# A change to a kernel

A Trainium2 kernel in raw Bass. Each change is traced through the code before it is run; then its result is given, and at the end why.

## The kernel

This version passes the check below. Parts that the changes do not touch are left out, as marked.

~~~python
from contextlib import ExitStack
import concourse.bass as bass
from concourse import mybir
ALU = mybir.AluOpType
# ... lines 5 to 10 stand in the diff
U = 8
R = 16
BANKS = 8
D = 256
FAR = 1e30
class Phase:
    def __init__(self, nc, name):
        self.nc, self.name, self.sems, self.ctx = nc, name, [], ExitStack()
    def sb(self, name, shape, dt=F32):
        return self.ctx.enter_context(self.nc.sbuf_tensor(f"{self.name}_{name}", shape, dt))
    def ps(self, name, shape, dt=F32):
        return self.ctx.enter_context(self.nc.psum_tensor(f"{self.name}_{name}", shape, dt))
    def sem(self, name):
        self.sems.append(self.nc.alloc_semaphore(f"{self.name}_{name}"))
        return self.sems[-1]
    def sem_per_slot(self, name, n=U):
        return [self.sem(f"{name}{j}") for j in range(n)]
    def close(self):
        self.nc.clear_and_free_semaphores(self.sems)
        self.nc.all_engine_barrier()
        self.ctx.close()
def peeled(engine, count, body):
    body(0, True)
    if count > 1:
        with engine.Fori(1, count) as i:
            body(i, False)
class Chain:
    def __init__(self, engine, sem):
        self.engine, self.sem, self.n = engine, sem, 0
    def __call__(self, instruction):
        self.n += 1
        instruction.then_inc(self.sem, 1)
        self.engine.wait_ge(self.sem, self.n)
def columns(t, c, n=1):
    return t[:, bass.ds(c, n)]
def constants(nc, k):
    ph = Phase(nc, "const")
    ramp_i = ph.sb("ramp_i", [P, k.TC], I32)
    filled, s_done = ph.sem("filled"), ph.sem("done")
    with nc.Block() as block:
        @block.gpsimd
        def _(pool):
            nc.gpsimd.memset(k.ones[:], 1.0).then_inc(filled, 1)
            nc.gpsimd.iota(ramp_i[:], pattern=[[1, k.TC]], base=0, channel_multiplier=0).then_inc(filled, 1)
            pool.wait_ge(filled, 2)
            nc.gpsimd.affine_select(out=k.ident[:], in_=k.ones[:], compare_op=ALU.is_equal, fill=0.0, base=0,
                                    pattern=[[-1, P]], channel_multiplier=1).then_inc(s_done, 1)
            nc.gpsimd.affine_select(out=k.before[:], in_=k.ones[:], compare_op=ALU.is_gt, fill=0.0, base=0,
                                    pattern=[[1, P]], channel_multiplier=-1).then_inc(s_done, 1)
        @block.vector
        def _(dve):
# ... lines 62 to 68 stand in the diff
    ph = Phase(nc, "load")
    E, TC, B = k.E, k.TC, k.TC // P
    raw_i = [ph.sb(f"raw_i{n}", [P, B, P], I32) for n in range(2)]
    raw = [ph.sb(f"raw{n}", [P, B, P]) for n in range(3)]
    pair = ph.sb("pair", [P, B, P, 2])
    row_form = ph.sb("row_form", [P, B, P, 5])
    prev_i, prev = ph.sb("prev_i", [P, B], I32), ph.sb("prev", [P, B])
    falls, most = ph.sb("falls", [P, B, P]), ph.sb("most", [P, 1])
    any_fall = ph.sb("any_fall", [1, 1])
    p_falls = ph.ps("p_falls", [P, 512])
    part = [ph.sb(f"part{n}", [P, B, P]) for n in range(2)]
    turned = [ph.ps(f"turned{n}", [P, B * P]) for n in range(5)]
    preset, landed, cast, turn, s_done = (ph.sem(n) for n in ("preset", "landed", "cast", "turn", "done"))
    step, summed, rows_made, rows_put = (ph.sem(n) for n in ("step", "summed", "rows_made", "rows_put"))
    full, rest = E // P, E % P
    def runs():
        for b in range(B):
            n = min(P, full - b * P)
            if n > 0:
                yield slice(0, n), b, slice(0, P), b * P * P, n, P
        if rest:
            yield slice(full % P, full % P + 1), full // P, slice(0, rest), full * P, 1, rest
    def before_runs():
        for b in range(B):
            lo, hi = max(1, b * P), min((b + 1) * P, -(-E // P))
            if hi > lo:
                yield slice(lo - b * P, hi - b * P), b, lo, hi
    n_landed = 64 * len(list(runs())) + 16 * len(list(before_runs()))
    with nc.Block() as block:
        @block.gpsimd
        def _(pool):
            nc.gpsimd.iota(prev_i[:], pattern=[[P * P, B]], base=-1, channel_multiplier=P).then_inc(preset, 1)
            for t in raw_i:
                nc.gpsimd.iota(t[:], pattern=[[P * P, B], [1, P]], base=0, channel_multiplier=P).then_inc(preset, 1)
        @block.sync
        def _(sp):
            sp.wait_ge(preset, 5)
            for at_rows, b, cols, at, n, w in runs():
                for field, t in ((a["src"], raw_i[0]), (a["dst"], raw_i[1]), (a["edge_weight"], raw[2])):
                    sp.dma_start(t[at_rows, b, cols], field[at:at + n * w].rearrange("(n w) -> n w", w=w)).then_inc(landed, 16)
                sp.dma_start(pair[at_rows, b, cols, :].rearrange("n w c -> n (w c)"),
                             a["edge_attr_2"][at:at + n * w, :].rearrange("(n w) c -> n (w c)", w=w)).then_inc(landed, 16)
            for at_rows, b, lo, hi in before_runs():
                sp.dma_start(prev_i[at_rows, b:b + 1],
                             a["dst"][(lo - 1) * P:(hi - 1) * P].rearrange("(n w) -> n w", w=P)[:, P - 1:P],
                             allow_slow_non_contiguous=True).then_inc(landed, 16)
            sp.wait_ge(rows_made, 5)
            for b in range(B):
                n = min(P, k.NT - b * P)
                sp.dma_start(rows[b * P * P:(b * P + n) * P, :].rearrange("(a p) f -> a (p f)", p=P),
                             row_form[0:n, b, :, :].rearrange("a p f -> a (p f)")).then_inc(rows_put, 16)
            sp.wait_ge(rows_put, 16 * B)
        @block.vector
        def _(dve):
            nc.vector.memset(raw[2][:], 0.0).then_inc(preset, 1)
            nc.vector.memset(pair[:], 0.0).then_inc(preset, 1)
            dve.wait_ge(landed, n_landed)
            for n in range(2):
                nc.vector.tensor_copy(raw[n][:], raw_i[n][:]).then_inc(cast, 1)
            for n in range(2):
                nc.vector.tensor_copy(part[n][:], pair[:, :, :, n]).then_inc(cast, 1)
            dve.wait_ge(cast, 4)
            for n, t in enumerate([raw[0], raw[1], raw[2], part[0], part[1]]):
                nc.vector.tensor_copy(row_form[:, :, :, n], t[:]).then_inc(rows_made, 1)
            chain = Chain(dve, step)
            chain(nc.vector.tensor_copy(prev[:], prev_i[:]))
            chain(nc.vector.tensor_tensor(falls[:, :, 0], prev[:], raw[1][:, :, 0], ALU.is_gt))
            chain(nc.vector.tensor_tensor(falls[:, :, 1:P], raw[1][:, :, 0:P - 1], raw[1][:, :, 1:P], ALU.is_gt))
            chain(nc.vector.tensor_reduce(most[:], falls[:].rearrange("p b q -> p (b q)"), AX.X, ALU.max))
            dve.wait_ge(summed, 1)
            chain(nc.vector.tensor_scalar(any_fall[:], p_falls[0:1, 0:1], 0.5, None, ALU.is_gt))
            chain(nc.vector.tensor_copy(k.unsorted[:], any_fall[:]))
            for n in range(5):
                dve.wait_ge(turn, n + 1)
                nc.vector.tensor_copy(k.fields[:, :, n], turned[n][:]).then_inc(s_done, 1)
# ... lines 144 to 154 left out
def rank_phase(nc, k, name, key, payload, width, target, only_if):
    ph = Phase(nc, name)
    NI, NT, NTH = k.NT // U, k.NT, k.NT
    key_i, part_i = ph.sb("key_i", [P, k.TC], I32), ph.sb("part_i", [P, k.TC], I32)
    high, low = ph.sb("high", [P, k.TC]), ph.sb("low", [P, k.TC])
    at_high = [ph.sb(f"at_high{n}", [P, NTH], BF16) for n in range(U)]
    at_low = [ph.sb(f"at_low{n}", [P, P], BF16) for n in range(U)]
# ... lines 162 to 164 left out
    starts = [ph.sb(f"starts{n}", [P, NTH]) for n in range(2)]
    counts, below, upto, zeros = (ph.sb(n, [P, NTH]) for n in ("counts", "below", "upto", "zeros"))
    picked = [ph.sb(f"picked{n}", [P, NTH], BF16) for n in range(2)]
# ... lines 168 to 171 left out
    p_count = p_same[0][:, 0:NTH]
# ... lines 173 to 182 left out
    def hots(i, j, first, which, sem_low, sem_high, mm):
        t = i * U + j
        nc.vector.tensor_scalar(at_low[j][:], k.ramp[:, 0:P], columns(low, t), None, ALU.is_equal).then_inc(sem_low, 1)
        nc.vector.tensor_scalar(at_high[j][:], k.ramp[:, 0:NTH], columns(high, t), None, ALU.is_equal).then_inc(sem_high, 1)
    with nc.Block() as block:
        @block.vector
        def _(dve):
            with engaged(dve):
# ... lines 191 to 194 left out
                chain(nc.vector.tensor_copy(high[:], part_i[:]))
# ... lines 196 to 207 left out
                chain(nc.vector.tensor_copy(below[:], p_rank[0][:, 0:NTH]))
                chain(nc.vector.tensor_tensor_scan(upto[:], p_rank[1][:, 0:NTH], zeros[:], 0.0, ALU.add, ALU.add))
                chain(nc.vector.tensor_tensor(below[:], below[:], upto[:], ALU.add))
                chain(nc.vector.tensor_tensor(starts[0][:], below[:], p_rank[1][:, 0:NTH], ALU.subtract))
                dve.sem_inc(prefix, 1)
                def tiles(i, first):
# ... lines 214 to 220 left out
                    for j in range(U):
# ... lines 222 to 230 left out
                        nc.vector.tensor_tensor(starts[(j + 1) % 2][:], starts[j % 2][:], p_add[j % 2][:, 0:NTH],
# ... lines 232 to 238 left out
                        nc.vector.tensor_tensor_reduce(picked[j % 2][:], at_high[j][:], p_rank[j % 2][:, 0:NTH], 1.0, 0.0,
# ... lines 240 to 246 left out
        def _(pe):
            with engaged(pe):
                def histogram(i, first):
                    for j in range(U):
                        pe.wait_ge(hist_hot, (i * U + j + 1) * 2)
                        nc.tensor.matmul(p_count, at_low[j][:], at_high[j][:], start=first and j == 0, stop=False,
# ... lines 253 to 255 left out
                nc.tensor.matmul(p_rank[0][:, 0:NTH], k.before[:], counts[:], start=True, stop=True)
                nc.tensor.matmul(p_rank[1][:, 0:NTH], k.ones[:], counts[:], start=True, stop=True).then_inc(prefix_mm, 1)
                def tiles(i, first):
                    def head(j):
# ... lines 260 to 263 left out
                        nc.tensor.transpose(p_turn[j % 2][:, 0:P], at_low[j][:], k.ident_bf[:]).then_inc(turned, 1)
                    head(0)
                    for j in range(U):
# ... lines 267 to 279 left out
                        nc.tensor.matmul(p_add[j % 2][:, 0:NTH], at_low[j][:], at_high[j][:], start=True,
# ... lines 281 to 285 left out
                        nc.tensor.matmul(p_rank[j % 2][:, 0:NTH], low_t[j % 2][:], starts[j % 2][:], start=True, stop=False)
                        pe.wait_ge(masked, t + 1)
                        nc.tensor.matmul(p_rank[j % 2][:, 0:NTH], earlier[j % 2][:], at_high[j][:], start=False,
# ... lines 289 to 300 left out
                        nc.scalar.copy(low_tb[j % 2][:], p_turn[j % 2][:, 0:P]).then_inc(copied, 1)
                        nc.scalar.copy(low_t[j % 2][:], p_turn[j % 2][:, 0:P]).then_inc(copied, 1)
                        if not first:
                            act.wait_ge(stored[j], i * 16)
                        nc.scalar.copy(row[:, j, :], payload(t)).then_inc(row_ready, 1)
                peeled(act, NI, tiles)
        @block.gpsimd
        def _(pool):
            with engaged(pool):
                def tiles(i, first):
                    for j in range(U):
                        t = i * U + j
                        pool.wait_ge(index_ready, t + 1)
                        pool.sem_inc(turn_pool, 1)
                        pool.wait_ge(row_ready, t + 1)
                        pool.sem_inc(turn_pool, 1)
                        nc.gpsimd.indirect_dma_start(target, bass.IndirectOffsetOnAxis(rank_i[:, j:j + 1], 0), row[:, j, :],
                                                     None, bounds_check=k.NP - 1, oob_is_err=False).then_inc(stored[j], 16)
                peeled(pool, NI, tiles)
                for j in range(U):
                    pool.wait_ge(stored[j], NI * 16)
    ph.close()
def rank_sources(nc, k, pos_out, ends, score):
    ph = Phase(nc, "rank_src")
    NT, NTH, BLOCKS, FOUR, TWO = k.NT, k.NT, k.NT // U, 4, 2 * U
    key_i, part_i = ph.sb("key_i", [P, k.TC], I32), ph.sb("part_i", [P, k.TC], I32)
    high, low = ph.sb("high", [P, k.TC]), ph.sb("low", [P, k.TC])
    at_low = ph.sb("at_low", [P, NT, P], BF16)
    at_high = [ph.sb(f"at_high{n}", [P, NTH], BF16) for n in range(U)]
    low_t = [ph.sb(f"low_t{n}", [P, P]) for n in range(U)]
    low_tb = [ph.sb(f"low_tb{n}", [P, P], BF16) for n in range(FOUR)]
    earlier = [ph.sb(f"earlier{n}", [P, P], BF16) for n in range(FOUR)]
    starts = [ph.sb(f"starts{n}", [P, NTH]) for n in range(FOUR)]
    counts, below, upto, zeros = (ph.sb(n, [P, NTH]) for n in ("counts", "below", "upto", "zeros"))
    picked = [ph.sb(f"picked{n}", [P, NTH], BF16) for n in range(2)]
    rank_f = ph.sb("rank_f", [P, U])
    take_src, take_dst = ph.sb("take_src", [P, TWO], I32), ph.sb("take_dst", [P, TWO], I32)
    of_src, of_dst = ph.sb("of_src", [P, TWO, 2]), ph.sb("of_dst", [P, TWO, 2])
    p_run = ph.ps("run", [P, 512])
    p_turn = [ph.ps(f"turn{n}", [P, 1024], BF16) for n in range(2)]
    p_same = [ph.ps(f"same{n}", [P, 512]) for n in range(2)]
    p_rank = [ph.ps(f"rank{n}", [P, 512]) for n in range(2)]
    digits, hist_low, hist_high, hist_mm = ph.sem("digits"), ph.sem("hist_low"), ph.sem("hist_high"), ph.sem("hist_mm")
    prefix, prefix_mm, high_hot = ph.sem("prefix"), ph.sem("prefix_mm"), ph.sem("high_hot")
    turned, copied_b, copied, same, masked = (ph.sem(n) for n in ("turned", "copied_b", "copied", "same", "masked"))
    ranked, added, snapped, picked_n, rank_kept = (ph.sem(n) for n in ("ranked", "added", "snapped", "picked_n", "rank_kept"))
    indexed, scored, turn_pool = ph.sem("indexed"), ph.sem("scored"), ph.sem("turn_pool")
    got = ph.sem_per_slot("got", 2)
    def after(engine, sem, count):
        if not isinstance(count, int) or count > 0:
            engine.wait_ge(sem, count)
    def walk(engine, stages):
        deepest = max(lag for lag, _ in stages)
        def tile(i, j):
            for lag, stage in stages:
                t = i * U + j - lag
                if isinstance(t, int) and not 0 <= t < NT:
                    continue
                stage(t, (j - lag) % U)
        for c in range(2 * U):
            tile(c // U, c % U)
        with engine.Fori(2, BLOCKS) as i:
            for j in range(U):
                tile(i, j)
        for j in range(deepest):
            tile(BLOCKS, j)
    with nc.Block() as block:
        @block.vector
        def _(dve):
            chain = Chain(dve, digits)
            chain(nc.vector.memset(zeros[:], 0.0))
            chain(nc.vector.tensor_copy(key_i[:], k.fields[:, :, 0]))
            chain(nc.vector.tensor_scalar(part_i[:], key_i[:], 7, None, ALU.logical_shift_right))
            chain(nc.vector.tensor_copy(high[:], part_i[:]))
# ... lines 375 to 384 stand in the diff
                hot_high(t, j, hist_high)
            walk(dve, [(0, histogram)])
            dve.wait_ge(hist_mm, NT)
            chain(nc.vector.tensor_copy(counts[:], p_run[:, 0:NTH]))
            dve.wait_ge(prefix_mm, 1)
            chain(nc.vector.tensor_copy(below[:], p_rank[0][:, 0:NTH]))
            chain(nc.vector.tensor_tensor_scan(upto[:], p_rank[1][:, 0:NTH], zeros[:], 0.0, ALU.add, ALU.add))
            chain(nc.vector.tensor_tensor(below[:], below[:], upto[:], ALU.add))
            chain(nc.vector.tensor_tensor(p_run[:, 0:NTH], below[:], p_rank[1][:, 0:NTH], ALU.subtract))
            dve.sem_inc(prefix, 1)
            def head(t, j):
                after(dve, ranked, t - U + 1)
                after(dve, added, t - U + 1)
                after(dve, picked_n, t - U + 1)
                hot_high(t, j, high_hot)
            def before_in_tile(t, j):
                dve.wait_ge(same, t + 1)
                after(dve, ranked, t - FOUR + 1)
                nc.vector.tensor_tensor(earlier[j % FOUR][:], p_same[j % 2][:, 0:P], k.before[:],
                                        ALU.mult).then_inc(masked, 1)
            def pick(t, j):
                dve.wait_ge(ranked, t + 1)
                dve.wait_ge(high_hot, t + 1)
                after(dve, picked_n, t - 1)
                if j == 0 and not (isinstance(t, int) and t < U):
                    dve.wait_ge(rank_kept, t // U if isinstance(t, int) else (t >> 3))
                nc.vector.tensor_tensor_reduce(picked[j % 2][:], at_high[j][:], p_rank[j % 2][:, 0:NTH], 1.0, 0.0,
                                               ALU.mult, ALU.add, rank_f[:, j:j + 1]).then_inc(picked_n, 1)
                if j == U - 1:
                    dve.wait_ge(picked_n, t + 1)
                    nc.vector.tensor_copy(columns(pos_out, t - U + 1, U), rank_f[:]).then_inc(rank_kept, 1)
            walk(dve, [(0, head), (2, before_in_tile), (4, pick)])
        @block.tensor
        def _(pe):
            def histogram(t, j):
                pe.wait_ge(hist_low, t + 1)
                pe.wait_ge(hist_high, t + 1)
                nc.tensor.matmul(p_run[:, 0:NTH], at_low[:, bass.ds(t, 1), :].rearrange("p o f -> p (o f)"), at_high[j][:],
                                 start=isinstance(t, int) and t == 0, stop=False, skip_group_check=True).then_inc(hist_mm, 1)
            walk(pe, [(0, histogram)])
            pe.wait_ge(digits, 7)
            nc.tensor.matmul(p_rank[0][:, 0:NTH], k.before[:], counts[:], start=True, stop=True)
            nc.tensor.matmul(p_rank[1][:, 0:NTH], k.ones[:], counts[:], start=True, stop=True).then_inc(prefix_mm, 1)
            pe.wait_ge(prefix, 1)
            def add(t, j):
                pe.wait_ge(high_hot, t + 1)
                pe.wait_ge(snapped, t + 1)
                nc.tensor.matmul(p_run[:, 0:NTH], at_low[:, bass.ds(t, 1), :].rearrange("p o f -> p (o f)"), at_high[j][:],
                                 start=False, stop=False, skip_group_check=True).then_inc(added, 1)
            def turn(t, j):
                after(pe, copied, t - 1)
                nc.tensor.transpose(p_turn[j % 2][:, 0:P],
                                    at_low[:, bass.ds(t, 1), :].rearrange("p o f -> p (o f)"), k.ident_bf[:]).then_inc(turned, 1)
            def match(t, j):
                pe.wait_ge(copied_b, t + 1)
                after(pe, masked, t - 1)
                nc.tensor.matmul(p_same[j % 2][:, 0:P], low_tb[j % FOUR][:], low_tb[j % FOUR][:],
                                 start=True, stop=True, skip_group_check=True).then_inc(same, 1)
            def rank(t, j):
                pe.wait_ge(copied, t + 1)
                pe.wait_ge(snapped, t + 1)
                after(pe, picked_n, t - 1)
                nc.tensor.matmul(p_rank[j % 2][:, 0:NTH], low_t[j][:], starts[j % FOUR][:], start=True, stop=False)
                pe.wait_ge(masked, t + 1)
                pe.wait_ge(high_hot, t + 1)
                nc.tensor.matmul(p_rank[j % 2][:, 0:NTH], earlier[j % FOUR][:], at_high[j][:], start=False,
                                 stop=True).then_inc(ranked, 1)
            walk(pe, [(2, add), (0, turn), (1, match), (3, rank)])
        @block.scalar
        def _(act):
            act.wait_ge(prefix, 1)
            def snap(t, j):
                after(act, added, t)
                after(act, ranked, t - FOUR + 1)
                nc.scalar.copy(starts[j % FOUR][:], p_run[:, 0:NTH]).then_inc(snapped, 1)
# ... lines 460 to 467 left out
        def _(pool):
            def block_of(i, half, uses):
                at = half * U
                nc.gpsimd.tensor_copy(take_src[:, at:at + U], columns(k.src_i, i * U, U)).then_inc(indexed, 1)
                nc.gpsimd.tensor_copy(take_dst[:, at:at + U], columns(k.dst_i, i * U, U)).then_inc(indexed, 1)
                pool.wait_ge(indexed, 2 * (i + 1))
                pool.sem_inc(turn_pool, 1)
                for j in range(at, at + U):
                    nc.gpsimd.indirect_dma_start(of_src[:, j, :], None, ends,
                                                 bass.IndirectOffsetOnAxis(take_src[:, j:j + 1], 0)).then_inc(got[half], 16)
                    nc.gpsimd.indirect_dma_start(of_dst[:, j, :], None, ends,
                                                 bass.IndirectOffsetOnAxis(take_dst[:, j:j + 1], 0)).then_inc(got[half], 16)
            def join(i, half, uses):
                at = half * U
                pool.wait_ge(got[half], 16 * 2 * U * uses)
                nc.gpsimd.tensor_tensor(columns(score, i * U, U), of_src[:, at:at + U, 0], of_dst[:, at:at + U, 1],
# ... lines 484 to 500 left out
def segments(nc, k, name, keys, rows, width, same_prev, same_next, whole, field=0):
# ... lines 502 to 507 left out
    preset, landed, s_done = ph.sem("preset"), ph.sem("landed"), ph.sem("done")
# ... lines 509 to 513 left out
    with nc.Block() as block:
# ... lines 515 to 530 left out
        def _(dve):
# ... lines 532 to 536 left out
            for out, a0, a1 in ((same_prev[:, :, 1:width], key[:, :, 1:width], key[:, :, 0:last]),
# ... lines 538 to 541 left out
                nc.vector.tensor_tensor(out, a0, a1, ALU.is_equal).then_inc(s_done, 1)
# ... lines 543 to 614 left out
def sorted_edges(nc, k, sorted_rows, dst_keys):
    ph = Phase(nc, "sorted")
    B, NT = k.TC // P, k.NT
# ... lines 618 to 620 left out
    preset, landed, split, turn, s_done, kept = (ph.sem(n) for n in ("preset", "landed", "split", "turn", "done", "kept"))
    with nc.Block() as block:
# ... lines 623 to 636 left out
        def _(dve):
# ... lines 638 to 641 left out
            for n in range(5):
                dve.wait_ge(turn, n + 1)
                nc.vector.tensor_copy(k.fields[:, :, n], turned[n][:]).then_inc(s_done, 1)
# ... lines 645 to 652 left out
def edge_columns(nc, k):
    ph = Phase(nc, "columns")
# ... lines 655 to 674 left out
def group_rows(table, base, n=ROWS):
    return table[bass.ds(base, n), :].rearrange("(p g) f -> p g f", g=G)
# ... lines 677 to 710 left out
def tile_rows(table, base, n=G):
    return table[bass.ds(base, n * P), :].rearrange("(g p) f -> p g f", p=P)
def plan(nc, k, dst_row, tables):
    ph = Phase(nc, "plan")
    NT, B, K = k.NT, k.TC // P, k.K
# ... lines 716 to 718 left out
    high_i, high = ph.sb("high_i", [P, B], I32), ph.sb("high", [P, B])
    passed = [ph.sb(f"passed{b}", [P, k.TC]) for b in range(B)]
# ... lines 721 to 734 left out
    with nc.Block() as block:
# ... lines 736 to 749 left out
        def _(dve):
# ... lines 751 to 756 left out
            chain(nc.vector.tensor_copy(high[:], high_i[:]))
            chain(nc.vector.tensor_scalar(last_col[:], tile[:], float(NT), FAR, ALU.is_ge, ALU.mult))
            chain(nc.vector.tensor_tensor(high[:], high[:], last_col[:], ALU.add))
            for b in range(B):
                chain(nc.vector.tensor_scalar(passed[b][:], wide[:, 0:k.TC], high[:, b:b + 1], None, ALU.is_ge))
# ... lines 762 to 776 left out
            for b in range(B):
                chain(nc.vector.tensor_scalar(onehot[b][:], k.edge_tile[:], tile[:, b:b + 1], None, ALU.is_equal))
# ... lines 779 to 824 left out
def by_step(nc, k, name, rows, out):
    ph = Phase(nc, name)
    B, HALF = k.TC // P, (k.K + 1) // 2
# ... lines 828 to 830 left out
    counted, cast, hot, spread_n, s_done = (ph.sem(n) for n in ("counted", "cast", "hot", "spread", "done"))
    with nc.Block() as block:
# ... lines 833 to 836 left out
        def _(dve):
# ... lines 838 to 840 left out
            for b in range(B):
                nc.vector.tensor_scalar(onehot[b][:], k.edge_tile[:], tile[:, b:b + 1], None, ALU.is_equal).then_inc(hot, 1)
            for n in range(2):
                dve.wait_ge(spread_n, n + 1)
                nc.vector.tensor_copy(out[:, n * HALF:(n + 1) * HALF], p_out[n][:, 0:HALF]).then_inc(s_done, 1)
# ... lines 846 to 854 left out
def merge(nc, k, name, base, out, table=None, weight=None, heads=None):
    ph = Phase(nc, name)
    NT, K, NI, LAG = k.NT, k.K, k.NT // U, 4
# ... lines 858 to 872 left out
    def addresses(engine, table, at, n):
        return nc.values_load_multi_w_load_instructions(table[0:1, bass.ds(at, n)], engines=[engine.engine], min_val=0,
                                                        max_val=R * D - D, skip_runtime_bounds_check_because=small)[1]
    def counts(engine, table, at, n):
        values = nc.values_load_multi_w_load_instructions(table[0:1, bass.ds(at, n)], engines=[engine.engine])[1]
# ... lines 878 to 883 left out
    with nc.Block() as block:
# ... lines 885 to 899 left out
        def _(dve):
            def go(i, first, n):
                for j in range(n):
# ... lines 903 to 905 left out
                    if weight is None:
                        ins = nc.vector.tensor_scalar(mask[j][:], k.ramp[:, 0:P], columns(k.dst_at, s), None, ALU.is_equal)
                    else:
                        ins = nc.vector.tensor_scalar(mask[j][:], k.ramp[:, 0:P], columns(k.dst_at, s), columns(weight, s),
                                                      ALU.is_equal, ALU.mult)
# ... lines 911 to 913 left out
        def _(pe):
            for g in range(BANKS):
                nc.tensor.matmul(banks[:, g * 512:g * 512 + D], k.ident[:], k.ramp[:, 0:D], start=True, stop=True
                                 ).then_inc(opened, 1)
            pe.wait_ge(planned, 64)
            def go(i, first, n):
                at = addresses(pe, places, i * (2 * U), 2 * n)
                for j in range(n):
# ... lines 922 to 924 left out
                    nc.tensor.matmul(banks[:, bass.ds(nc.s_assert_within(
                        at[2 * j + 1], 0, (BANKS - 1) * 512, skip_runtime_bounds_check_because=small), D)], mask[j][:], rows[:, bass.ds(at[2 * j], D)],
# ... lines 927 to 980 left out
        def _(pool):
            pool.wait_ge(planned, 64)
            def block(c, i, j, first):
                t = i * R + j
                if table is not None:
                    nc.gpsimd.tensor_copy(take_i[:, j:j + LAG], columns(k.src_i, t, LAG)).then_inc(indexed, 1)
# ... lines 987 to 1000 left out
                for n in range(LAG):
                    nc.gpsimd.indirect_dma_start(rows[:, (j + n) * D:(j + n + 1) * D], None, table,
                                                 bass.IndirectOffsetOnAxis(take_i[:, j + n:j + n + 1], 0)
# ... lines 1004 to 1023 left out
def shares_by_edge(nc, k, shares, out):
    ph = Phase(nc, "share_in")
    NI = k.NT // U
# ... lines 1027 to 1030 left out
    with nc.Block() as block:
        @block.gpsimd
        def _(pool):
            def tiles(i, first):
                for j in range(U):
                    t = i * U + j
                    if j % HALF == 0:
# ... lines 1038 to 1040 left out
                        nc.gpsimd.tensor_copy(take_i[:, j:j + HALF], columns(k.pos_i, t, HALF)).then_inc(indexed, 1)
                        pool.wait_ge(indexed, 2 * i + j // HALF + 1)
                        pool.sem_inc(turn_pool, 1)
                    nc.gpsimd.indirect_dma_start(got[:, j:j + 1], None, shares,
                                                 bass.IndirectOffsetOnAxis(take_i[:, j:j + 1], 0)).then_inc(got_in[j], 16)
            peeled(pool, NI, tiles)
        @block.vector
        def _(dve):
            def tiles(i, first):
                for j in range(U):
                    dve.wait_ge(got_in[j], 16 * (i + 1))
                    if j % HALF == HALF - 1:
                        nc.vector.tensor_copy(columns(out, i * U + j - HALF + 1, HALF), got[:, j - HALF + 1:j + 1]).then_inc(copied, 1)
# ... lines 1054 to 1356 left out
def score_pass(nc, k, name, layer, table_src, table_dst=None, out=None, put=None, messages=None):
    ph = Phase(nc, name)
    NI, LAG = k.NT // U, 4
# ... lines 1360 to 1368 left out
    with nc.Block() as block:
        @block.scalar
        def _(act):
            def index(t, j, late):
# ... lines 1373 to 1376 left out
                nc.scalar.copy(take_a[:, j:j + 1], columns(k.src_i, t)).then_inc(indexed, 1)
                if b is not None:
                    nc.scalar.copy(take_b[:, j:j + 1], columns(k.dst_i, t)).then_inc(indexed, 1)
# ... lines 1380 to 1390 left out
        def _(pool):
            def store(t, j):
                pool.wait_ge(scored, t + 1)
                pool.sem_inc(turn_pool, 1)
                nc.gpsimd.indirect_dma_start(put, bass.IndirectOffsetOnAxis(pos_i[:, j:j + 1], 0), score[:, j, :],
                                             None, bounds_check=k.NP - 1, oob_is_err=False).then_inc(put_s[j], 16)
            def tiles(i, first):
                for j in range(U):
# ... lines 1399 to 1404 left out
                    nc.gpsimd.indirect_dma_start(a[j][:], None, table_src,
                                                 bass.IndirectOffsetOnAxis(take_a[:, j:j + 1], 0)).then_inc(got_a[j], 16)
                    if b is not None:
                        nc.gpsimd.indirect_dma_start(b[j][:], None, table_dst,
                                                     bass.IndirectOffsetOnAxis(take_b[:, j:j + 1], 0)).then_inc(got_b[j], 16)
# ... lines 1410 to 1418 left out
        def _(dve):
            def tiles(i, first):
                for j in range(U):
# ... lines 1422 to 1427 left out
                    if layer == 2:
# ... lines 1429 to 1432 left out
                        nc.vector.tensor_copy(pos_i[:, j:j + 1], columns(k.pos_i, t))
                        nc.vector.tensor_copy(score[:, j, 1:2], k.fields[:, bass.ds(t, 1), 0])
                        nc.vector.tensor_tensor_reduce(z0[:], z1[:], k.attn[:], 1.0, 0.0, ALU.mult, ALU.add,
                                                       score[:, j, 0:1]).then_inc(scored, 1)
                    else:
                        fwd, rev = k.fields[:, bass.ds(t, 1), 3], k.fields[:, bass.ds(t, 1), 4]
                        nc.vector.tensor_scalar(z0[:, 0:64], a[j][:, 64:128], rev, None, ALU.mult)
                        s(nc.vector.tensor_scalar(z0[:, 64:68], a[j][:, 132:136], rev, None, ALU.mult))
                        nc.vector.scalar_tensor_tensor(messages[:, bass.ds(t, 1), 0:64].rearrange("p o f -> p (o f)"),
                                                       a[j][:, 0:64], fwd, z0[:, 0:64], ALU.mult, ALU.add)
                        s(nc.vector.scalar_tensor_tensor(z1[:, 0:4], a[j][:, 128:132], fwd, z0[:, 64:68], ALU.mult, ALU.add))
                        s(nc.vector.scalar_tensor_tensor(out[:, bass.ds(t, 1), :].rearrange("p o f -> p (o f)"),
# ... lines 1445 to 1449 left out
def to_rows(nc, k, name, cols, rows):
    ph = Phase(nc, name)
    p = ph.ps("p", [P, k.TC])
    turned, s_done = ph.sem("turned"), ph.sem("done")
    with nc.Block() as block:
        @block.tensor
        def _(pe):
            for b in range(k.TC // P):
# ... lines 1458 to 1460 left out
        def _(dve):
            dve.wait_ge(turned, 1)
            nc.vector.tensor_copy(rows[:].rearrange("p b q -> p (b q)"), p[:]).then_inc(s_done, 1)
    ph.close()
def powers(nc, k, name, rows, most, power):
    ph = Phase(nc, name)
    less = ph.sb("less", [P, k.TC // P, P])
# ... lines 1468 to 1477 left out
def divide(nc, k, name, power, total, share):
    ph = Phase(nc, name)
    below, inverse = ph.sb("below", [P, k.TC // P, P]), ph.sb("inverse", [P, k.TC // P, P])
# ... lines 1481 to 1537 left out
def head_powers(nc, k, scores):
    ph = Phase(nc, "head_pow")
    NT = k.NT
# ... lines 1541 to 1545 left out
    with nc.Block() as block:
        @block.gpsimd
        def _(pool):
            nc.gpsimd.iota(place_i[:], pattern=[[P, NT]], base=0, channel_multiplier=1).then_inc(counted, 1)
            pool.wait_ge(step, 4)
            nc.gpsimd.partition_all_reduce(all_most[:], most[:], P, bass.bass_isa.ReduceOp.max).then_inc(reduced, 1)
# ... lines 1552 to 1568 left out
def head_shares(nc, k, powers):
    hold = Phase(nc, "heads")
    B, NT = k.TC // P, k.NT
# ... lines 1572 to 1574 left out
    cols = [ph.sb(f"cols{n}", [P, k.TC]) for n in range(4)]
    p = [ph.ps(f"p{n}", [P, k.TC]) for n in range(4)]
    cleared, split, turned, s_done = (ph.sem(n) for n in ("cleared", "split", "turned", "done"))
    with nc.Block() as block:
        @block.vector
        def _(dve):
            for n in range(4):
                nc.vector.memset(cols[n][:, NT:k.TC], 0.0).then_inc(cleared, 1)
                nc.vector.tensor_copy(cols[n][:, 0:NT], powers[:, :, n]).then_inc(split, 1)
            for n in range(4):
                dve.wait_ge(turned, n + 1)
                nc.vector.tensor_copy(rows[n][:].rearrange("p b q -> p (b q)"), p[n][:]).then_inc(s_done, 1)
# ... lines 1587 to 1599 left out
    p = [ph.ps(f"p{n}", [P, k.TC]) for n in range(4)]
    step, shared, turned, s_done = (ph.sem(n) for n in ("step", "shared", "turned", "done"))
    with nc.Block() as block:
        @block.vector
        def _(dve):
# ... lines 1605 to 1609 left out
            for n in range(4):
                dve.wait_ge(turned, n + 1)
                nc.vector.tensor_copy(powers[:, :, n], p[n][:, 0:NT]).then_inc(s_done, 1)
# ... lines 1613 to 1621 left out
def weights(nc, k, a):
# ... lines 1623 to 1631 left out
    p_flat = ph.ps("p_flat", [P, 512])
    p_attn = ph.ps("p_attn", [P, 512])
    landed, turned, s_done = ph.sem("landed"), ph.sem("turned"), ph.sem("done")
    loads = [(square[n][:], a[name].rearrange("(d p) i -> p d i", p=P)) for n, name in enumerate(names)]
    loads += [(flat[0][:], a["L3_gnn_W_forward"]), (flat[1][:], a["L3_gnn_W_reverse"])]
    loads += [(k.w1[:, :, 0:D], a["L1_gnn_w_nbr"].rearrange("(c p) o -> p c o", p=P)),
              (k.w1[:, :, D:2 * D], a["L1_gnn_w_own"].rearrange("(c p) o -> p c o", p=P)),
              (k.own_bias[:], a["L1_gnn_bias"].rearrange("(o f) -> o f", o=1).to_broadcast([P, D])),
              (k.bias0[:, 0:D], a["L0_gnn_b"].rearrange("(o f) -> o f", o=1).to_broadcast([P, D])),
              (k.bias0[:, D:D + 1], a["L0_gnn_mag_b"].rearrange("(o f) -> o f", o=1).to_broadcast([P, 1])),
              (k.attn[:], a["L2_gnn_W_attn"].to_broadcast([P, D])),
              (k.fc_bias[:], a["L2_gnn_b_fc"].rearrange("(o f) -> o f", o=1).to_broadcast([P, D]))]
    thin = [(k.w0[:, c, D:D + 1], a["L0_gnn_mag_w"][:, c * P:(c + 1) * P].rearrange("o p -> p o")) for c in range(2)]
    thin += [(attn0[:, d, s:s + 1], a["L0_gnn_attn_w"][:, s * D + d * P:s * D + (d + 1) * P].rearrange("o p -> p o"))
             for d in range(2) for s in range(2)]
    thin += [(bias0[:, d:d + 1], a["L0_gnn_b"][d * P:(d + 1) * P].rearrange("(p o) -> p o", o=1)) for d in range(2)]
    thin += [(attn3[:, n:n + 1], a["L3_gnn_attn_forward"][0, n:n + 1, :].rearrange("o p -> p o")) for n in range(4)]
    with nc.Block() as block:
        @block.sync
        def _(sp):
            for to, frm in loads + thin:
                sp.dma_start(to, frm, allow_slow_non_contiguous=True).then_inc(landed, 16)
        @block.tensor
        def _(pe):
            pe.wait_ge(landed, 16 * len(loads + thin))
            for n in range(4):
                for c in range(2):
                    for d in range(2):
                        nc.tensor.transpose(p_turn[n][:, c * D + d * P:c * D + (d + 1) * P],
                                            square[n][:, d, c * P:(c + 1) * P], k.ident[:])
            for n in range(2):
                for c in range(2):
                    nc.tensor.transpose(p_flat[:, (c * 2 + n) * 64:(c * 2 + n) * 64 + 64], flat[n][:, c * P:(c + 1) * P],
                                        k.ident[0:64, 0:64])
            for c in range(2):
                for d in range(2):
                    nc.tensor.matmul(p_attn[:, 2 * c:2 * c + 2], square[0][:, d, c * P:(c + 1) * P], attn0[:, d, :],
                                     start=d == 0, stop=d == 1)
                for n in range(2):
                    nc.tensor.matmul(p_attn[:, 8 + (c * 2 + n) * 4:12 + (c * 2 + n) * 4], flat[n][:, c * P:(c + 1) * P],
                                     attn3[:], start=True, stop=True)
            pe.wait_ge(spread_out, 2)
            for d in range(2):
                ins = nc.tensor.matmul(p_attn[:, 4:6], bias_rows[:, d, :], attn0[:, d, :], start=d == 0, stop=d == 1)
            ins.then_inc(turned, 1)
        @block.vector
        def _(dve):
            dve.wait_ge(landed, 16 * len(loads + thin))
            nc.vector.tensor_tensor(k.both_bias[:], k.own_bias[:], k.fc_bias[:], ALU.add).then_inc(s_done, 1)
            for d in range(2):
                nc.vector.tensor_scalar(bias_rows[:, d, :], k.ones[:], bias0[:, d:d + 1], None, ALU.mult).then_inc(spread_out, 1)
            dve.wait_ge(turned, 1)
            to = [k.w0[:, :, 0:D], k.w2[:, :, 0:D], k.w2[:, :, D:2 * D], k.w2[:, :, 2 * D:3 * D]]
            for n in range(4):
                nc.vector.tensor_copy(to[n], p_turn[n][:].rearrange("p (c o) -> p c o", c=2)).then_inc(s_done, 1)
            nc.vector.tensor_copy(k.w3[:, :, 0:P], p_flat[:, 0:2 * P].rearrange("p (c o) -> p c o", c=2)).then_inc(s_done, 1)
            nc.vector.tensor_copy(k.w0[:, :, D + 1:D + 3], p_attn[:, 0:4].rearrange("p (c o) -> p c o", c=2)).then_inc(s_done, 1)
            nc.vector.tensor_copy(k.w3[:, :, P:P + 8], p_attn[:, 8:24].rearrange("p (c o) -> p c o", c=2)).then_inc(s_done, 1)
            nc.vector.tensor_copy(k.bias0[:, D + 1:D + 3], p_attn[:, 4:6]).then_inc(s_done, 1)
    ph.close()
class Kept:
    pass
def gnn_kernel(nc, a, out, check=None):
    k = Kept()
    k.N, k.E = a["x"].shape[0], a["src"].shape[0]
    k.NT = -(-max(k.N, k.E) // (P * U)) * U
    k.NP = k.NT * P
    k.TC = -(-(k.NT + U) // P) * P
    B = k.TC // P
    assert k.N == k.E and k.N % G == 0
    def dram(name, shape):
        return nc.dram_tensor(name, shape, F32).ap()
    with ExitStack() as ctx:
        def sb(name, shape, dt=F32):
            return ctx.enter_context(nc.sbuf_tensor(name, shape, dt))
# ... lines 1707 to 1713 stand in the diff
        k.dst_row, k.weight_row = sb("dst_row", [P, B, P]), sb("weight_row", [P, B, P])
        k.edge_tile, k.dst_at = sb("edge_tile", [P, k.K + 1]), sb("dst_at", [P, k.K + 1])
        k.d_prev, k.d_next, k.d_whole = sb("d_prev", [P, B, P]), sb("d_next", [P, B, P]), sb("d_whole", [P, B])
        until_heads = ctx.enter_context(ExitStack())
        def early(name, shape, dt=F32):
            return until_heads.enter_context(nc.sbuf_tensor(name, shape, dt))
        k.w0, k.w1 = early("w0", [P, 2, D + 3]), early("w1", [P, 2, 2 * D])
        k.w2, k.w3 = early("w2", [P, 2, 3 * D]), early("w3", [P, 2, P + 8])
        k.bias0, k.own_bias = early("bias0", [P, D + 3]), early("own_bias", [P, D])
        k.attn, k.fc_bias, k.both_bias = early("attn", [P, D]), early("fc_bias", [P, D]), early("both_bias", [P, D])
        k.products = {0: [(D + 3, k.w0)], 1: [(2 * D, k.w1)],
                      2: [(2 * D, k.w2[:, :, 0:2 * D]), (D, k.w2[:, :, 2 * D:3 * D])], 3: [(P + 8, k.w3)], 4: []}
        sorted_rows, k.dst_keys = dram("sorted_rows", (k.NP, 5)), dram("dst_keys", (k.NP,))
        scores, shares = dram("scores", (k.NP, 2)), dram("shares", (k.NP, 1))
        k.plan = [nc.dram_tensor(n, (1, w), I32).ap() for n, w in
                  (("places", 2 * k.K + 2), ("needs", (k.K + 1) // 2), ("flush_at", k.NT), ("free_at", k.NT))]
        h0, ends0 = dram("h0", (k.NP, D)), dram("ends0", (k.NP, 2))
        h1, from_src, to_dst, h2, h3 = (dram(n, (k.NP, w)) for n, w in
                                        (("h1", D), ("from_src", D), ("to_dst", D), ("h2", D), ("h3", P + 8)))
        mix0, own1, x2, own2, x3 = (dram(n, (k.NP, D)) for n in ("mix0", "own1", "x2", "own2", "x3"))
        constants(nc, k)
        weights(nc, k, a)
        load_edges(nc, k, a, sorted_rows)
        rank_phase(nc, k, "by_dst", k.fields[:, :, 1],
                   lambda t: k.fields[:, bass.ds(t, 1), :].rearrange("p o f -> p (o f)"), 5, sorted_rows,
                   only_if=k.unsorted)
        sorted_edges(nc, k, sorted_rows, k.dst_keys)
        segments(nc, k, "dst_seg", k.dst_keys.rearrange("(r c) -> r c", c=1), k.NT, P, k.d_prev, k.d_next, k.d_whole)
        edge_columns(nc, k)
        plan(nc, k, k.dst_row, k.plan)
        node_pass(nc, k, 0, a["x"], tables=(h0, ends0))
        hold = Phase(nc, "soft0")
        score = hold.sb("score", [P, k.TC])
        rows, most, power, total = (hold.sb(n, [P, B, P]) for n in ("rows", "most", "power", "total"))
        at_step = hold.sb("at_step", [P, k.K + 1])
        zero = hold.sem("zero")
        with nc.Block() as block:
            @block.vector
            def _(dve):
                nc.vector.memset(score[:], 0.0).then_inc(zero, 1)
        rank_sources(nc, k, k.pos_i, ends0, score)
        to_rows(nc, k, "rows0", score, rows)
        segment_reduce(nc, k, "max0", rows, k.d_prev, k.d_next, k.d_whole, "max", most)
        powers(nc, k, "pow0", rows, most, power)
        segment_reduce(nc, k, "sum0", power, k.d_prev, k.d_next, k.d_whole, "sum", total)
        divide(nc, k, "share0", power, total, rows)
        by_step(nc, k, "steps0", rows, at_step)
        merge(nc, k, "merge0", h0, mix0, table=h0, weight=at_step)
        hold.close()
        node_pass(nc, k, 1, a["x"], mixed_in=mix0, tables=(h1, own1))
        hold = Phase(nc, "soft1")
        at_step = hold.sb("at_step", [P, k.K + 1])
        by_step(nc, k, "steps1", k.weight_row, at_step)
        merge(nc, k, "merge1", own1, x2, table=h1, weight=at_step)
        hold.close()
        node_pass(nc, k, 2, x2, tables=(from_src, to_dst, h2, own2))
        score_pass(nc, k, "score2", 2, from_src, to_dst, put=scores)
        shares_by_source(nc, k, scores, shares)
        hold = Phase(nc, "soft2")
        share, rows = hold.sb("share", [P, k.TC]), hold.sb("rows", [P, B, P])
        at_step = hold.sb("at_step", [P, k.K + 1])
        zero = hold.sem("zero")
        with nc.Block() as block:
            @block.vector
            def _(dve):
                nc.vector.memset(share[:], 0.0).then_inc(zero, 1)
        shares_by_edge(nc, k, shares, share)
        to_rows(nc, k, "rows2", share, rows)
        by_step(nc, k, "steps2", rows, at_step)
        merge(nc, k, "merge2", own2, x3, table=h2, weight=at_step)
        hold.close()
        node_pass(nc, k, 3, x3, tables=(h3,))
        until_heads.close()
        hold = Phase(nc, "soft3")
# ... lines 1788 to 1791 left out
        merge(nc, k, "merge3", x3, out, heads=(
            lambda t: messages[:, bass.ds(t, 1), :].rearrange("p o f -> p (o f)"),
            lambda t: head_scores[:, bass.ds(t, 1), :].rearrange("p o f -> p (o f)")))
# ... lines 1795 to 1812 left out
~~~

## The check

Each version is built for the chip and then run in the instruction-level simulator with its race detector on. The run must end, and the outputs must be finite and agree with the reference within bounds. A version can fail by a data race, a semaphore race, a deadlock, NaN or inf, wrong values, a read of memory that it has not written, or a refusal by the build. The simulator fills memory that was never written with NaN and refuses most reads of bytes that still belong to an earlier tile.

## Change 1, to the kernel above

~~~diff
--- before.py
+++ after.py
@@ -5,6 +5,7 @@
 ACT = mybir.ActivationFunctionType
 AX = mybir.AxisListType
 F32 = mybir.dt.float32
+F16 = mybir.dt.float16
 BF16 = mybir.dt.bfloat16
 I32 = mybir.dt.int32
 P = 128
@@ -62,7 +63,8 @@
             nc.vector.memset(k.pos_i[:], 0).then_inc(s_done, 1)
             dve.wait_ge(filled, 2)
             nc.vector.tensor_copy(k.ramp[:], ramp_i[:]).then_inc(s_done, 1)
-            dve.wait_ge(s_done, 4)
+            nc.vector.tensor_copy(k.ramp_h[:], ramp_i[:]).then_inc(s_done, 1)
+            dve.wait_ge(s_done, 5)
             nc.vector.tensor_copy(k.ident_bf[:], k.ident[:]).then_inc(s_done, 1)
     ph.close()
 def load_edges(nc, k, a, rows):
@@ -375,10 +377,10 @@
             chain(nc.vector.tensor_scalar(part_i[:], key_i[:], P - 1, None, ALU.bitwise_and))
             chain(nc.vector.tensor_copy(low[:], part_i[:]))
             def hot_low(t, j):
-                nc.vector.tensor_scalar(at_low[:, bass.ds(t, 1), :].rearrange("p o f -> p (o f)"), k.ramp[:, 0:P],
+                nc.vector.tensor_scalar(at_low[:, bass.ds(t, 1), :].rearrange("p o f -> p (o f)"), k.ramp_h[:, 0:P],
                                         columns(low, t), None, ALU.is_equal).then_inc(hist_low, 1)
             def hot_high(t, j, done):
-                nc.vector.tensor_scalar(at_high[j][:], k.ramp[:, 0:NTH], columns(high, t), None, ALU.is_equal).then_inc(done, 1)
+                nc.vector.tensor_scalar(at_high[j][:], k.ramp_h[:, 0:NTH], columns(high, t), None, ALU.is_equal).then_inc(done, 1)
             def histogram(t, j):
                 hot_low(t, j)
                 after(dve, hist_mm, t - U + 1)
@@ -1707,7 +1709,7 @@
         k.ones, k.ident, k.before = sb("ones", [P, P]), sb("ident", [P, P]), sb("before", [P, P])
         k.unsorted = sb("unsorted", [1, 1], I32)
         k.ident_bf = sb("ident_bf", [P, P], BF16)
-        k.ramp = sb("ramp", [P, k.TC])
+        k.ramp, k.ramp_h = sb("ramp", [P, k.TC]), sb("ramp_h", [P, k.TC], F16)
         k.fields = sb("fields", [P, k.TC, 5])
         k.src_i, k.dst_i, k.pos_i = (sb(n, [P, k.TC], I32) for n in ("src_i", "dst_i", "pos_i"))
         k.K = 2 * k.NT - 1
~~~

### Trace

1. The diff, hunk by hunk.
 - Hunk 1 adds the name `F16`.
 - Hunk 2, in `constants`, adds a DVE copy of `ramp_i` (int32) into `k.ramp_h`, incrementing `s_done`, and raises the wait from 4 to 5.
 - Hunk 3, in `rank_sources`, makes `hot_low` read `k.ramp_h[:, 0:P]` and `hot_high` read `k.ramp_h[:, 0:NTH]` instead of `k.ramp`.
 - Hunk 4 allocates `ramp_h`, [P, TC] fp16, beside `ramp`.

2. The count on `s_done`. Pool gives two increments (`k.ident`, `k.before`). DVE gives one for `memset(k.pos_i)`, one for `k.ramp` and now one for `k.ramp_h`. That is five before `dve.wait_ge(s_done, 5)`. The sixth comes from the `k.ident_bf` copy, which stands behind the wait. Could a different mix reach 5? Exactly five increments exist ahead of it, so every one must have arrived, both Pool ones included. With the old 4, five available increments would have let the copy start without `ident`; the raised number keeps them matched. No cycle: Pool waits only on `filled`.

3. Is `ramp_i` written before the new read? Pool's `memset(k.ones)` and `iota(ramp_i)` each add 1 to `filled`, and DVE passes `dve.wait_ge(filled, 2)` before both copies. The new neighbour before it writes `k.ramp`, a different tensor; both only read `ramp_i`. No dependency lies between the two copies, so the missing wait between them harms nothing.

4. Who writes `ramp_h` before `rank_sources`? Only the new copy, over all TC columns, and its completion is included in the wait for 5 on DVE. `ph.close()` then does `clear_and_free_semaphores` and `all_engine_barrier()`. `rank_sources` runs after weights, loading, planning and a node pass, each a phase of its own. `ramp_h` is allocated in the kernel's `ctx`, not in a phase, so its bytes are not handed on. The read ranges 0:P and 0:NTH sit inside TC, since TC is NT + 8 rounded up to 128.

5. Is fp16 exact here? The ramp holds 0, 1, ..., TC-1. fp16 has 11 significant bits, so integers through 2048 are exact. `hot_low` uses 0..127. `hot_high` uses 0..NT-1, and `p_run[:, 0:NTH]` lies in a [P, 512] PSUM tensor, so NT is at most 512. The scalars `columns(low, t)` and `columns(high, t)` remain fp32. The Trainium skill says VectorE computes in fp32 and converts a pointer scalar from its own dtype, so ramp 127 against low 127.0 compares equal and 126 does not. Output 0 or 1 is exact in bf16, as before.

6. Operand legality. `tensor_scalar` takes one fp16 SBUF tensor, one [P, 1] fp32 scalar and a bf16 output in SBUF. The stream converts fp16, and int32 to fp16 in the new copy is an ordinary cast. There is no accumulation. Could the faster mode matter? All 16-bit operands with unit step may reach the four-element mode, which the skill says takes the port pair shared with GpSimd exclusively; that delays a party but leaves bytes alone. The overlap hazard of that mode needs output over input: `at_low`/`at_high` and `ramp_h` are distinct tensors.

7. Does faster DVE work expose reuse? Trip t=0: `hot_low` writes `at_low` slot 0, `hot_high` writes `at_high[0]`. At t=8, `after(dve, hist_mm, 1)` holds `at_high[0]` until matmul 0 is done. At t=NT-1 the wait is `hist_mm` >= NT-8, the tile that last used slot 7. In the second walk `head` waits `ranked`, `added` and `picked_n` at t-7, so t=8 needs 1 of each, tile 0's reader in each case. Every order rests on semaphores, and each increment stays on its instruction.

8. Space: growth is 2·TC bytes per partition. `turned` holds five PSUM tensors of TC·4 bytes beside the one-bank `p_falls`; eight banks then suggest TC at most 512, hence about 1 KiB. The sizes are left out, so the total cannot be formed.

9. Weighing: no fault emerged. The riskiest new access is the `k.ramp_h` read in `hot_high`; the copy counted under `dve.wait_ge(s_done, 5)` and the phase barrier close it, and exactness to 2048 covers the values. The remaining doubt is the unseen SBUF total. The forecast is a pass.

Verdict before the run: it passes the check (chance of passing: 92 in 100).

### Result

The version passed the check. It also gave the right result on a Trainium2 chip.

## Why change 1 passed

A near version read memory that it had not written, or went out of bounds:

~~~text
RuntimeError: Attempt to read data for sbuf tensor ramp_h (id: 12) accessed memory that's uninitialized
~~~

From that version to this one:

~~~diff
--- before.py
+++ after.py
@@ -64,5 +64,6 @@
             dve.wait_ge(filled, 2)
             nc.vector.tensor_copy(k.ramp[:], ramp_i[:]).then_inc(s_done, 1)
-            dve.wait_ge(s_done, 4)
+            nc.vector.tensor_copy(k.ramp_h[:], ramp_i[:]).then_inc(s_done, 1)
+            dve.wait_ge(s_done, 5)
             nc.vector.tensor_copy(k.ident_bf[:], k.ident[:]).then_inc(s_done, 1)
     ph.close()
~~~

The easiest place to break was the new tensor's first read. `hot_low` and `hot_high` in `rank_sources` now take `k.ramp_h[:, 0:P]` and `k.ramp_h[:, 0:NTH]`, and allocating `ramp_h` writes nothing into it. The line that keeps this right is `nc.vector.tensor_copy(k.ramp_h[:], ramp_i[:]).then_inc(s_done, 1)` in `constants`. It stands behind `dve.wait_ge(filled, 2)`, so the iota has landed, and it covers all TC columns. The raised `dve.wait_ge(s_done, 5)` and the barrier in `ph.close()` put it before every later phase.

The near version lacks that copy and keeps the wait at 4. Its message names `ramp_h` as uninitialized; the first reader is likely `hot_low` at tile 0, though the message names no instruction.

The wait count also fits: two Pool selects, the memset and two copies make five increments, so 5 means that `k.ident` is written.

The values stay exact. fp16 holds integers through 2048 (arithmetic), and by the Trainium skill's VectorE page the engine computes in fp32 and reads a [P, 1] scalar at its own dtype. The deciding rule, written before read, comes from the check and the message.

The trace in hindsight. The forecast was right. Step 4 decided it: it asked who writes `ramp_h` and found the single copy, counted under the wait for 5. Steps 2 and 3 support it with the five increments and the `filled` wait. No step that carries the forecast is false, but step 2 overstates one point: Pool issues the `k.ident` select before the `k.before` select and its queue is in order, so any four of the five increments would in practice include `ident`'s; only the count alone does not show it. Step 8 rested on sizes that are left out; the pass settles that the SBUF total fits. Step 5's exactness claim is borne out for the inputs run, by the simulator's values and by the correct result on the chip.

To carry over. When reads move to a new low-precision copy of a constant, find the instruction that fills that very tensor over the whole range read, and recount any semaphore wait which the filling instruction's increment joins.
